# A change to a kernel

A Trainium2 kernel in Tile. Each change is traced through the code before it is run; then its result is given, and at the end why.

## The inputs

From the reference program:

~~~python
kernel_name = 'mk_cond_resid_d4_seqx_r4_20ee24'
~~~

The reference program's inputs, by name, type and shape:

~~~text
x: float32 [4, 512, 512]
cond_2048: float32 [4, 512]
L0_cond_W_emb: float32 [512, 1024]
L0_cond_b_emb: float32 [1024]
L0_cond_g_norm: float32 [512]
L0_cond_W_qkv: float32 [512, 1536]
L0_cond_g_q: float32 [32]
L0_cond_g_k: float32 [32]
L0_cond_W_out: float32 [512, 512]
L1_cond_W_ih: float32 [512, 1536]
L1_cond_W_hh: float32 [512, 1536]
L1_cond_b_ih: float32 [1536]
L1_cond_b_hh: float32 [1536]
L3_cond_b: float32 [512]
~~~

## The kernel

This version passes the check below. Parts that the changes do not touch are left out, as marked.

~~~python
from contextlib import ExitStack
import concourse.bass as bass
import concourse.tile as tile
from concourse import mybir
from concourse.masks import make_identity
F16 = mybir.dt.float16
F32 = mybir.dt.float32
I32 = mybir.dt.int32
AF = mybir.ActivationFunctionType
ALU = mybir.AluOpType
AX = mybir.AxisListType
ENG = mybir.EngineType
B, T, D, H = 4, 512, 512, 16
P = 128
NB = T // 32
# ... lines 16 to 19 left out
PE_SLOT = 1150
SLOT0, NS0 = 1300, 64
OFF2 = 120
WARM = 384
GI_T = 2
PR0 = {k: (-180, 2) for k in ("LK", "S", "TP", "AV")}
PR0["RL"] = (-140, 0)
PR = dict(LX=(86, 0), XH=(-226, 0), Q=(-27, 0), R=(-389, 0), ON=(-294, 0),
          TO=(-110, 0), WO=(-65, 0), GI=(-82, 0), C1=(489, 0),
# ... lines 29 to 35 stand in the diff
        self.name, self.deps, self.chunks, self.stages = name, list(deps), list(chunks), list(stages)
        self.acq, self.rel, self.settle = list(acq), list(rel), settle
        self.after = list(after)
        self.prio = prio
        self.ci = 0
        self.si = 0
        self.started = False
        self.pe_step = None
        self.next_stage = None
        self.done = None
        self.stage_lag = stage_lag or [1] * len(self.stages)
class Queue:
    def __init__(self, caps):
        self.free = dict(caps)
        self.pending = []
        self.step = 0
    def add(self, tasks):
        self.pending = sorted(self.pending + list(tasks), key=lambda t: t.prio)
    def _ready(self, t):
        return (all(d.done is not None and d.done <= self.step for d in t.deps)
                and all(d.started for d in t.after))
    def _start(self, t):
# ... lines 58 to 62 left out
        for tag in t.acq:
            need[tag] = need.get(tag, 0) + 1
        if any(self.free[tag] < n for tag, n in need.items()):
            return False
        for tag in t.acq:
# ... lines 68 to 70 left out
    def _finish_chunks(self, t):
        t.pe_step = self.step
        t.next_stage = self.step + (t.stage_lag[0] if t.stages else 0)
        if not t.stages:
            self._complete(t)
    def _complete(self, t):
        t.done = self.step + t.settle
        for tag in t.rel:
            self.free[tag] += 1
    def head(self, budget):
        left = dict(budget)
        for t in self.pending:
            if t.done is not None:
                continue
            if not t.chunks and not t.started and self._start(t):
                t.pe_step = self.step
                t.next_stage = self.step
                if not t.stages:
                    self._complete(t)
                    continue
            if t.started and t.ci >= len(t.chunks) and t.si < len(t.stages) and t.next_stage <= self.step:
                ops = t.stages[t.si]
                cost = {}
                for e, c, _ in ops:
                    cost[e] = cost.get(e, 0) + c
                if all(left.get(e, 1e9) >= c or left.get(e) == budget.get(e) for e, c in cost.items()):
# ... lines 97 to 101 left out
                    if t.si == len(t.stages):
# ... lines 103 to 106 left out
    def pe(self, budget):
        left = budget
        self.cols = 0
        for t in self.pending:
            if t.done is not None or t.ci >= len(t.chunks):
# ... lines 112 to 114 left out
            while t.ci < len(t.chunks) and t.chunks[t.ci][0] <= left:
                c, fn = t.chunks[t.ci]
                fn()
                left -= c
                self.cols += COLS.get(c, 512)
                t.ci += 1
            if t.ci == len(t.chunks):
# ... lines 122 to 124 left out
    def flush(self, until, budget=1e9, fill=None, hook={}):
        n = 0
        while not all(t.done is not None and t.done <= self.step for t in until):
            self.head({})
            used = self.pe(budget)
            if fill:
                fill(used)
            self.step += 1
            n += 1
            if n in hook:
                hook[n]()
            assert n < 10000, [t.name for t in until if t.done is None]
def body(ctx, tc, x, cond, W_emb, b_emb, g_norm, W_qkv, g_q, g_k, W_out, W_ih, W_hh, b_ih, b_hh, L3_b, out):
    nc = tc.nc
    PS = bass.MemoryType.PSUM
    cst = ctx.enter_context(tc.tile_pool(name="cst", bufs=1))
# ... lines 141 to 147 left out
    def pm(name):
        return pb.tile([P, 512], F32, name=name, tag="m", bufs=2)
    ident = cst.tile([P, P], F32, name="ident")
    make_identity(nc, ident)
    wsI = cst.tile([P, P], F32, name="wsI")
    nc.vector.tensor_scalar(wsI, ident, WS, 1.0, ALU.mult, ALU.mult)
    bones = cst.tile([P, 32], F32, name="bones")
    nc.vector.memset(bones, 0.0)
    nc.vector.tensor_reduce(bones[:, 0:4], ident.rearrange("p (q s) -> p q s", q=4), AX.X, ALU.add)
    brow = cst.tile([P, 1], F32, name="brow")
    nc.vector.tensor_reduce(brow, ident.rearrange("p (q s) -> p q s", q=4)[:, :, 4:8], AX.XY, ALU.add)
    rows = cst.tile([34, P], F32, name="rows")
    VT = cst.tile([P, 34], F32, name="VT")
    gnT, beT, l3T = VT[:, 0:4], VT[:, 4:12], VT[:, 12:16]
    condT = VT[:, 16:32].rearrange("p (b j) -> p j b", j=4)
    gkk = cst.tile([P, 1], F32, name="gkk")
    def load_rows():
        nc.sync.dma_start(rows[16:32, :], cond.rearrange("b (j p) -> (b j) p", p=P))
        nc.sync.dma_start(rows[0:4, :], g_norm.rearrange("(j p) -> j p", p=P))
        nc.sync.dma_start(rows[4:12, :], b_emb.rearrange("(j p) -> j p", p=P))
        nc.sync.dma_start(rows[12:16, :], L3_b.rearrange("(j p) -> j p", p=P))
        for n, g in ((32, g_q), (33, g_k)):
            nc.sync.dma_start(rows[n:n + 1, :].rearrange("o (q s) -> o q s", q=4),
                              g.unsqueeze(0).unsqueeze(0).to_broadcast([1, 4, 32]))
        pvt = pm("pvt")
        nc.tensor.transpose(pvt[:, 0:34], rows, ident[0:34, 0:34])
# ... lines 174 to 178 left out
    RS = cst.tile([P, NB], F32, name="RS")
    Whi = cst.tile([P, 4, 3, D], F16, name="Whi")
    Wlo = cst.tile([P, 4, 3, D], F16, name="Wlo")
    V = cst.tile([P, 16, D], F32, name="V")
    bias = cst.tile([P, 3, D], F32, name="bias")
    bhn = cst.tile([P, P], F32, name="bhn")
    zz = cst.tile([P, 512], F16, name="zz")
    ZT = [cst.tile([P, 2, 16, 4], F32, name=f"ZT{i}") for i in range(2)]
    D0 = [cst.tile([P, 16, 2], F32, name=f"D0{i}") for i in range(2)]
    BT = [cst.tile([P, 4, 8, 4], F16, name=f"BT{i}") for i in range(2)]
# ... lines 189 to 197 left out
    def keep_warm(n, to=None):
# ... lines 199 to 202 left out
    KD = drm.tile([2, 4, P, B, T], F16, name="KD")
    XD = [drm.tile([P, 2, 4, B, P], F16, name=f"XD{k}") for k in range(4)]
    WD = {n: drm.tile([P, 2, 4, D], F16, name=f"WD{n}") for n in ("o", "q", "r", "z", "n")}
    GD = [drm.tile([4, B, 32, 3, P], F32, name=f"GD{i}") for i in range(NB)]
# ... lines 207 to 233 left out
    EARLY = ("rt", "QS", "qh", "ql", "sq", "rv", "rq", "mx", "nb", "ls", "rqs", "nrq")
    ear = ctx.enter_context(tc.tile_pool(name="ear", bufs=1))
    def at(name, shape, dt=F32, bufs=1, tag=None):
        return (ear if name in EARLY else att).tile(shape, dt, name=name, tag=tag or name, bufs=bufs)
    def x_rows(i):
        return x[:, 32 * i:32 * i + 32, :]
    def load_x(i):
        xb = at("xb", [P, D], bufs=3)
        nc.sync.dma_start(xb, x_rows(i))
        return xb
    def transpose4(dst, src, js=range(4)):
        for j in js:
            nc.tensor.transpose(dst[:, 128 * j:128 * j + 128], src[:, 128 * j:128 * j + 128], ident)
    def ab(t):
        return t.rearrange("p j b -> p (j b)").unsqueeze(2).to_broadcast([P, 16, 32])
    def lt(name, shape, dt=F32, bufs=1, tag=None):
        return lat.tile(shape, dt, name=name, tag=tag or name, bufs=bufs)
    KSC, WSC = {}, {}
    def load_ks(c):
        ks = ksp.tile([96, 2, B, T], F16, name="KS", tag="KS", bufs=3)
        for part, src in ((0, 0), (1, 1), (2, 0)):
            nc.sync.dma_start(ks[32 * part:32 * part + 32],
                              KD[src, c // 2, 64 * (c % 2):64 * (c % 2) + 64].rearrange("(q d) b t -> d q b t", q=2))
        return ks
    WR = {}
    def load_w(n):
        WR[n] = lt(f"WR{n}", [P, 2, 4, D], F16)
# ... lines 261 to 267 stand in the diff
        s = {}
        def add(name, h=0, **k):
            pr = (PR0, PR1)[i] if i < 2 else PR
            p, dp = pr[name[:2] if name[:2] in pr else name[0]]
            t = Task(name, prio=100 * i + p + dp * h + (OFF2 if i == 2 and p < 0 else 0), **k)
            tl.append(t)
            return t
        def ldx():
            s["xb"] = load_x(i)
        def ldxh():
            XN_[i // 4] = at("xhl", [P, 2, 4, B, P], F16)
            nc.sync.dma_start(XN_[i // 4], XD[i // 4])
        if not first:
            LX = add(f"LX{i}", acq=[] if pre_q else ["xb"], stages=[[("DMA", 0, ldx)]], settle=3)
        if i == 2 or (i > 2 and i % 4 == 0):
            XT_[i // 4] = add(f"XH{i}", deps=[XT_[i // 4 - 1]] if i > 2 else [], acq=["xhl"], stages=[[("DMA", 0, ldxh)]], settle=4)
        def turn(dst, src, tag="m"):
            def piece(j):
                def f():
                    if j == 0:
                        s[dst] = pb.tile([P, 512], F32, name="pt_", tag=tag, bufs=2)
                    transpose4(s[dst], s[src], (j,))
# ... lines 290 to 292 left out
        def qch(j, part):
            def f():
                if j == 0 and part == 0:
                    s["pq"] = pm("pq")
                for n in range(2 * part, 2 * part + 2):
                        a, wi, k = MMS[n]
                        xa = s[("xh", "xl")[a]] if pre_q else XN_[i // 4][:, a]
                        xa = xa[:, k, :, 32 * (i % 4):32 * (i % 4) + 32]
                        o = s["pq"][:, 128 * j:128 * j + 128].rearrange("p (b t) -> p b t", b=4)
                        nc.tensor.matmul(o, (s["wq"] if pre_q else WR["q"])[:, wi, k, 128 * j:128 * j + 128], xa, start=(n == 0), stop=(n == 11))
            return f
        def qs0():
            s["qh"] = at("qh", [P, 4, P], F16)
            s["sq"] = at("sq", [P, 4, P])
            f4 = s["pq"].rearrange("p (j t) -> p j t", j=4)
            nc.scalar.activation(s["qh"], f4, AF.Copy, scale=IWS)
            nc.scalar.activation(s["sq"], f4, AF.Square, scale=IWS)
        def qs1():
            s["ql"] = at("ql", [P, 4, P], F16)
# ... lines 312 to 318 stand in the diff
                part, q = n // 4, n % 4
                src = ("qh", "qh", "ql")[part]
                nc.sync.dma_start(s["QS"][32 * part:32 * part + 32, :, q, :], s[src][32 * q:32 * q + 32])
        if not pre_q:
            Q = add(f"Q{i}", deps=[XT_[i // 4]] + last["R"], acq=["m", "q", "QS"], chunks=[(111, qch(j, u)) for j in range(4) for u in range(6)],
                    stages=[[("ACT", 960, qs0)], [("DVE", 600, qs1), ("DMA", 0, qs2)]], rel=["m"] + (["xhl"] if i % 4 == 3 else []))
        def rch():
            s["pr"] = pm("pr")
# ... lines 327 to 329 left out
        def rs0():
            v = at("rv", [P, 16])
            rt = at("rt", [P, 4, 32])
            nc.vector.transpose(rt.rearrange("p j r -> p (j r)"), s["pr"][:, 0:128])
            nc.vector.tensor_scalar(v.rearrange("p (j q) -> p j q", j=4), rt[:, :, 0:4], 1.0 / 32, EPS, ALU.mult, ALU.add)
            rq = at("rq", [P, 16])
            s["mx"] = at("mx", [P, 16], bufs=3)
            s["nb"] = at("nb", [P, 16], bufs=3)
            s["ls"] = at("ls", [P, 16], bufs=3)
# ... lines 339 to 342 left out
        def rs1():
            rq = s["rs"][0]
            s["rqs"] = at("rqs", [P, 16], bufs=3)
            nc.gpsimd.tensor_scalar(s["rqs"], rq, 1.0 / KS_SCALE, 1.0, ALU.mult, ALU.mult)
            s["nrq"] = at("nrq", [P, 16], bufs=3)
            nc.gpsimd.tensor_scalar(s["nrq"], rq, -1.0 / KS_SCALE, 1.0, ALU.mult, ALU.mult)
        if pre_q:
            R = Task(f"R{i}")
            R.started, R.done = True, 0
            for tag in ("xb", "QS", "L"):
                q_.free[tag] -= 1
        else:
            R = add(f"R{i}", deps=[Q], acq=["m", "L"], chunks=[(330, rch)], stages=[[("DVE", 410, rs0), ("Pool", 4800, lambda: None)]], rel=["m", "q"], settle=2)
        last["R"] = [R]
        s["ks"], s["PX"], s["PT"] = {}, {}, {}
        def ldk(j):
            def f():
                s["ks"][j] = load_ks(j)
# ... lines 361 to 366 left out
        def sch(j, q, u):
            def f():
                if u == 0:
                    s[("s", j, q)] = pb.tile([P, 512], F32, name="ps", tag="s", bufs=2)
                t = s[("s", j, q)]
                for b in (2 * u, 2 * u + 1):
                    nc.tensor.matmul(t[32 * b:32 * b + 32, :], s["QS"][:, j, q, 32 * b:32 * b + 32],
                                     s["ks"][2 * j + q // 2][:, q % 2, b, :], start=True, stop=True, skip_group_check=True)
            return f
        def smax(j, q):
            def f():
                h = 4 * j + q
                nc.vector.tensor_reduce(s["mx"][:, h:h + 1], s[("s", j, q)], AX.X, ALU.max)
                (nc.vector if first else nc.gpsimd).tensor_tensor(s["nb"][:, h:h + 1], s["mx"][:, h:h + 1], s["nrq"][:, h:h + 1], ALU.mult)
            return f
        def sexp(j, q):
            def f():
                h = 4 * j + q
                pe_ = at("PX", [P, D], bufs=4)
                s["PX"][h] = pe_
                nc.scalar.activation(pe_, s[("s", j, q)], AF.Exp, bias=s["nb"][:, h:h + 1], scale=s["rqs"][:, h:h + 1],
                                     accum_out=s["ls"][:, h:h + 1])
# ... lines 389 to 391 left out
                def f():
                    if j == 0:
                        s[("pt", h)] = pb.tile([P, 512], F32, name="ptp", tag="s" if ps else "m", bufs=2)
                    transpose4(s[("pt", h)], s["PX"][h], (j,))
                return f
            return [(109, piece(j)) for j in range(4)]
        def tps(h):
            def f():
                s["PT"][h] = at("PT", [P, 4, P], bufs=4)
                pt_ = s["PT"][h].rearrange("p k t -> p (k t)")
                if first and h % 2:
                    nc.vector.tensor_copy(pt_, s[("pt", h)])
                else:
                    nc.scalar.activation(pt_, s[("pt", h)], AF.Copy)
            return f
        def avch(h, kt):
            def f():
                if h == 0 and kt == 0:
                    s["po"] = pb.tile([P, 512], F32, name="po", tag="O", bufs=1)
                for b in range(B):
                    nc.tensor.matmul(s["po"][32 * b:32 * b + 32, 32 * h:32 * h + 32],
                                     s["PT"][h][:, kt, 32 * b:32 * b + 32], V[:, 4 * b + kt, 32 * h:32 * h + 32],
                                     start=(kt == 0), stop=(kt == 3), skip_group_check=True)
            return f
        for j in range(4):
            for q in range(4):
                h = 4 * j + q
                if q % 2 == 0:
                    lks[h // 2] = lk = add(f"LK{i}.{h}", h, acq=["KS"], stages=[[("DMA", 0, ldk(h // 2))]], settle=3)
                STask[h] = add(f"S{i}.{h}", h, deps=[R, lk], acq=["s", "P"], after=last["S"], chunks=[(138, sch(j, q, u)) for u in range(2)],
                               stages=[[("DVE", 600, smax(j, q)), ("Pool", 150, lambda: None)], [("ACT", 720, sexp(j, q))]],
                               rel=["s"] + (["KS"] if q % 2 == 1 else []), settle=int(first))
                last["S"] = [STask[h]]
                TPs[h] = add(f"TP{i}.{h}", h, deps=[STask[h]], after=last["TP"], acq=["m", "PT"], chunks=tpch(h),
                             stages=[[("ACT", 490, tps(h))]], rel=["m", "P"], settle=int(first))
                last["TP"] = [TPs[h]]
                dep = [TPs[h]] + ([prev_av] if prev_av else [])
                AVs[h] = add(f"AV{i}.{h}", h, deps=dep, chunks=[(137, avch(h, kt)) for kt in range(4)],
                             acq=["O"] if h == 0 else [], rel=["PT"])
                prev_av = AVs[h]
        def recip():
            s["rl"] = at("rl", [P, 16])
            nc.vector.reciprocal(s["rl"], s["ls"])
        def on():
            recip()
            rl = s["rl"]
            s["o"] = at("o", [P, D])
            nc.vector.tensor_tensor(s["o"].rearrange("p (h d) -> p h d", h=16), s["po"].rearrange("p (h d) -> p h d", h=16),
                                    rl.unsqueeze(2).to_broadcast([P, 16, 32]), ALU.mult)
        def tos():
            s["oh"] = at("oh", [P, 4, P], F16, tag="x1h")
            s["ol"] = at("ol", [P, 4, P], F16, tag="x1l")
            of = s["oh"].rearrange("p j t -> p (j t)")
            nc.scalar.activation(of, s["pto"], AF.Copy)
            nc.vector.tensor_tensor(s["ol"].rearrange("p j t -> p (j t)"), s["pto"], of, ALU.subtract)
        def resid(dst, j, start):
            J = slice(128 * j, 128 * j + 128)
            nc.tensor.matmul(dst[:, J], s["xb"][:, J], wsI, start=start, stop=False)
            nc.tensor.matmul(dst[:, J], s["o"][:, J], wsI, start=False, stop=False)
        def woch(j, part):
            def f():
                if j == 0 and part < 0:
                    s["pw"] = pm("pw")
                if part < 0:
                    resid(s["pw"], j, True)
                for n in range(max(2 * part, 0), 2 * part + 2):
                        a, wi, k = MMS[n]
                        xa = ("oh", "ol")[a]
                        nc.tensor.matmul(s["pw"][:, 128 * j:128 * j + 128], WR["o"][:, wi, k, 128 * j:128 * j + 128],
                                         s[xa][:, k, :], start=False, stop=(n == 11))
            return f
        def wos():
            X1[i] = lt("x1", [P, D], bufs=3)
            s["x1h"] = at("x1h", [P, 4, P], F16)
            nc.scalar.activation(s["x1h"].rearrange("p j t -> p (j t)"), s["pw"], AF.Copy, scale=IWS)
            nc.scalar.activation(X1[i], s["pw"], AF.Copy, scale=IWS)
        def wos1():
            s["x1l"] = at("x1l", [P, 4, P], F16)
            nc.vector.scalar_tensor_tensor(s["x1l"].rearrange("p j t -> p (j t)"), s["pw"], IWS,
                                           s["x1h"].rearrange("p j t -> p (j t)"), ALU.mult, ALU.subtract)
        def chain():
            ON = add(f"ON{i}", deps=[AVs[15]], acq=["o"], stages=[[("DVE", 800, on)]], stage_lag=[1], rel=["O", "QS", "L"])
            TO = add(f"TO{i}", deps=[ON], acq=["m"], chunks=turn("pto", "o"), stages=[[("ACT", 480, tos), ("DVE", 600, lambda: None)]], rel=["m"], settle=1)
            WO = add(f"WO{i}", deps=[TO, LX], acq=["m", "x1"], chunks=[(230 if u < 0 else 111, woch(j, u)) for j in range(4) for u in range(-1, 6)],
                     stages=[[("ACT", 960, wos)], [("DVE", 600, wos1)]], rel=["m", "xb", "o"], settle=1)
            gis = []
            for g, n in enumerate("rzn"):
                def gch(g, n, part):
                    def f():
                        if part == 0:
                            s["pgi" + n] = pm("pgi")
                        c = slice(256 * (part // 12), 256 * (part // 12) + 256)
                        a, wi, k = MMS[part % 12]
                        nc.tensor.matmul(s["pgi" + n][:, c], s[("x1h", "x1l")[a]][:, k, :], WR[n][:, wi, k, c],
                                         start=(part % 12 == 0), stop=(part % 12 == 11))
                    return f
                def gst(g, n):
                    def f():
                        gs = at("gs", [P, 4, P])
                        pj = "p (j q s) -> p q j s"
                        nc.vector.tensor_tensor(gs.rearrange("p q (j s) -> p q j s", j=4), s["pgi" + n].rearrange(pj, j=4, q=4),
                                                bias[:, g].rearrange(pj, j=4, q=4), ALU.add)
                        nc.sync.dma_start(GD[i][:, :, :, g, :].rearrange("q b t c -> (b t) q c"), gs)
                    return f
                gis.append(add(f"GI{i}{n}", deps=[WO], acq=["m", "gi"], chunks=[(108, gch(g, n, p)) for p in range(24)],
                               stages=[[("DVE", 600, gst(g, n))]], rel=["m", "gi"], settle=1))
        if first:
            add("RL0", deps=[STask[15]], stages=[[("DVE", 170, recip)]])
        else:
            chain()
        if not pre_q:
            return tl
        def qall(w, XHL):
            def f():
                s["wq"], (s["xh"], s["xl"]) = w, XHL[0]
                for j in range(4):
                    for u in range(6):
                        qch(j, u)()
            return f
# ... lines 511 to 517 stand in the diff
            for n in "orzn":
                load_w(n)
            nx["ldk"](2)()
            load_w("q")
            nx["lk"][2].started, nx["lk"][2].done = True, q_.step
            q_.free["KS"] -= 1
            rl = s["rl"]
            o = s["o"] = at("o", [P, D])
            pto, pw = pm("pto"), pm("pw")
            ohl = at("ohl", [P, 2, 4, P], F16, tag="xhl")
            oh, ol = ohl[:, 0], ohl[:, 1]
            for j in range(4):
                nc.vector.tensor_tensor(o[:, J[j]].rearrange("p (h d) -> p h d", h=4),
                                        s["po"][:, J[j]].rearrange("p (h d) -> p h d", h=4),
                                        rl[:, 4 * j:4 * j + 4].unsqueeze(2).to_broadcast([P, 4, 32]), ALU.mult)
            for j in range(4):
                nc.tensor.transpose(pto[:, J[j]], o[:, J[j]], ident)
            p4 = pto.rearrange("p (j t) -> p j t", j=4)
            nc.scalar.activation(oh, p4, AF.Copy)
# ... lines 537 to 541 left out
            q_.add(ahead)
            q_.flush(ahead)
            X1[i] = lt("x1", [P, D], bufs=3)
            xh, xl = at("x1h", [P, 4, P], F16), at("x1l", [P, 4, P], F16)
            def wo(j):
                resid(pw, j, True)
                for n, (a, wi, k) in enumerate(MMS[:4] + MMS[8:] + MMS[4:8]):
                    nc.tensor.matmul(pw[:, J[j]], WR["o"][:, wi, k, J[j]], (oh, ol)[a][:, k, :], start=False, stop=(n == 11))
            def x1(j):
                nc.scalar.activation(xh[:, j], pw[:, J[j]], AF.Copy, scale=IWS)
                nc.vector.scalar_tensor_tensor(xl[:, j], pw[:, J[j]], IWS, xh[:, j], ALU.mult, ALU.subtract)
                nc.scalar.activation(X1[i][:, J[j]], pw[:, J[j]], AF.Copy, scale=IWS)
            pg = {}
            def gik(k):
                for n in "rzn":
                    if k == 0:
                        pg[n] = pm("pgn") if n == "n" else pb.tile([P, 512], F32, name="pgi" + n, tag="s", bufs=2)
# ... lines 559 to 564 left out
            x1(0)
            av(0)
            wo(1)
            x1(1)
# ... lines 569 to 572 left out
            x1(2)
            wo(3)
            gik(1)
            x1(3)
# ... lines 577 to 580 left out
            for g, n in enumerate("rzn"):
                gs[n] = at("gs" + n, [P, 4, P], tag=("gs", "PT", "o")[g], bufs=(1, 4, 1)[g])
# ... lines 583 to 585 left out
            for tag in ("QS", "L", "xb"):
                q_.free[tag] += 1
            q_.free["x1"] -= 1
            q_.free["P"] += 3
            for n in range(3):
                for t in nx["heads"][n]:
                    t.started, t.done, t.ci = True, q_.step, len(t.chunks)
            return gs
        return dict(tasks=tl, q=qall, qs=qst, qd=qd, r=rch, rs=rs0, rsn=lambda: rsqrt_ops(*s["rs"], 16, ear, nc.vector),
# ... lines 595 to 597 left out
    with ExitStack() as pre_ctx:
        pre = pre_ctx.enter_context(tc.tile_pool(name="pre", bufs=1))
        pre_ctx.enter_context(tc.manual_schedule(engines={ENG.PE, ENG.DVE, ENG.Activation, ENG.Pool, ENG.SP}))
        def pt(name, shape, dt=F32, bufs=1, tag=None):
            return pre.tile(shape, dt, name=name, tag=tag or name, bufs=bufs)
        def stage(src):
            w = pt("wst", [P, 2, D], bufs=5)
# ... lines 605 to 611 left out
        def load_xp(i):
            XS[i] = pt("xp", [P, D], bufs=8)
# ... lines 614 to 621 left out
        def scale_shift():
            pss = pb.tile([P, 512], F32, name="pss", tag="O", bufs=1)
            nc.tensor.matmul(pss[:, 0:256], zz[:, 0:128], zz[:, 0:256], start=True, stop=True, skip_group_check=True)
            for k in range(4):
                for u in range(4):
                    nc.tensor.matmul(pss[32 * u:32 * u + 4, 0:256], condT[:, k, :],
                                     WE[k][:, u // 2, 256 * (u % 2):256 * (u % 2) + 256],
                                     start=False, stop=(k == 3), skip_group_check=True)
            sr = pt("junk", [P, D])[:, 0:256]
            nc.vector.tensor_copy(sr, pss[:, 0:256])
            pst = pb.tile([P, 512], F32, name="pst", tag="O", bufs=1)
            for v in range(2):
                nc.tensor.transpose(pst[:, 128 * v:128 * v + 128], sr[:, 128 * v:128 * v + 128], ident)
            ss = pt("ss", [P, 8, 4])
            nc.vector.tensor_tensor(ss.rearrange("p (u v) b -> p u v b", u=4),
                                    pst[:, 0:256].rearrange("p (v u r) -> p u v r", v=2, u=4)[:, :, :, 0:4],
                                    beT.rearrange("p (u v) -> p u v", u=4).unsqueeze(3).to_broadcast([P, 4, 2, 4]), ALU.add)
            nc.vector.scalar_tensor_tensor(AC, ss[:, 0:4, :], 1.0, gnT.unsqueeze(2).to_broadcast([P, 4, 4]),
# ... lines 640 to 642 left out
        def x_sq(kt, c):
            if c == 0:
                sq_[kt] = pt("ssq", [P, 4], bufs=2)
            junk = pt("junk", [P, D])
# ... lines 647 to 653 left out
        def x_newton(kt):
            v = pt("ssv", [P, 4], bufs=2)
            nc.vector.tensor_scalar(v, sq_[kt], 1.0 / D, EPS, ALU.mult, ALU.add)
            gens.append(rsqrt_ops(RS[:, 4 * kt:4 * kt + 4], v, 4, pre, nc.vector))
        YS, PY, XN, XHL = {}, {}, {}, {}
        def x_y(i):
            YS[i] = XS[i]
            nc.scalar.activation(YS[i], XS[i], AF.Copy, scale=RS[:, i:i + 1])
        def x_t(i, tag=None):
            PY[i] = pb.tile([P, 512], F32, name="py", tag=tag, bufs=2 if tag == "s" else 1) if tag else pm("py")
            transpose4(PY[i], YS[i])
        def x_n(i, e):
            kt = i // 4
            if i % 4 == 0:
                XHL[kt] = (pt("XH", [P, 4, B, P], F16, bufs=2), pt("XL", [P, 4, B, P], F16, bufs=2))
            XN[i] = pt("xnp", [P, D], bufs=4)
# ... lines 670 to 676 left out
        def x_hl(i, e):
            kt, c = i // 4, i % 4
            xm4 = XN[i].rearrange("p (j b t) -> p j b t", j=4, b=4)
            XH, XL = XHL[kt]
            nc.scalar.activation(XH[:, :, :, 32 * c:32 * c + 32], xm4, AF.Copy)
# ... lines 682 to 691 left out
        WKV = pt("WKV", [P, 2, 4, 2, D], F16)
        for i in range(4, 8):
            load_xp(i)
        def kv_split(k):
            nc.scalar.activation(WKV[:, 0, k], W4[k], AF.Copy, scale=WS)
# ... lines 697 to 715 left out
            def f(w):
                if n == "q":
                    o = wq[:, :, 2 * m:2 * m + 2]
                else:
                    o = pt("wsp", [P, 2, 2, D], F16, bufs=2)
                nc.scalar.activation(o[:, 0], w, AF.Copy, scale=WS)
                nc.vector.scalar_tensor_tensor(o[:, 1], w, WS, o[:, 0], ALU.mult, ALU.subtract)
                if n == "q":
                    return [(WD[n][:, :, 2 * m + k, :], o[:, :, k]) for k in range(2)]
                return [(WD[n][:, :, 2 * m:2 * m + 2, :], o)]
            return rows_2k(src, c0, m), f
        def ih(gates, k, scale):
            def f(w):
                o = pt("wsp", [P, 2, 2, D], F16, bufs=2)
                nc.scalar.activation(o[:, 0], w, AF.Copy, scale=scale)
                nc.vector.scalar_tensor_tensor(o[:, 1], w, scale, o[:, 0], ALU.mult, ALU.subtract)
                if len(gates) == 2:
                    return [(WD[g][:, :, k, :], o[:, :, u, :]) for u, g in enumerate(gates)]
                return [(WD[gates][:, :, 2 * k:2 * k + 2, :], o)]
            return (rows_k(W_ih, 0, k) if len(gates) == 2 else rows_2k(W_ih, 1024, k)), f
        def hh(g, k):
            def f(w):
                ks = slice(k, k + 1) if g == 0 else slice(2 * k, 2 * k + 2)
                gs = slice(0, 2) if g == 0 else slice(2, 3)
                hi, lo = (v[:, ks, gs].rearrange("p k g c -> p (k g) c") for v in (Whi, Wlo))
                nc.scalar.activation(hi, w, AF.Copy, scale=WS)
                nc.vector.scalar_tensor_tensor(lo, w, WS, hi, ALU.mult, ALU.subtract)
                return []
            return (rows_k(W_hh, 0, k) if g == 0 else rows_2k(W_hh, 1024, k)), f
        def gate_bias(g):
            def f(w):
                nc.scalar.activation(bias[:, g], w[:, 0], AF.Copy, scale=WS if g < 2 else 2 * WS)
                nc.vector.scalar_tensor_tensor(bias[:, g], w[:, 1], WS, bias[:, g], ALU.mult, ALU.add)
                if g == 2:
                    for qq in range(4):
                        r = slice(32 * qq, 32 * qq + 32)
                        nc.gpsimd.tensor_scalar(bhn[r, :].rearrange("p (j s) -> p j s", j=4),
                                                w[r, 1].rearrange("p (j q s) -> p q j s", j=4, q=4)[:, qq],
                                                brow[r], WS, ALU.mult, ALU.mult)
                return []
# ... lines 756 to 759 left out
        wq = V[:, 3:16:4, :].bitcast(F16).rearrange("p k (w c) -> p w k c", w=2)
        def later_load(n):
# ... lines 762 to 764 left out
            w = pt("wst", [P, 2, D], bufs=5)
            for u, srcv in enumerate((b_ih, b_hh)):
                nc.sync.dma_start(w[:, u], srcv[512 * src:512 * src + 512].unsqueeze(0).to_broadcast([P, 512]))
# ... lines 768 to 771 left out
        def proj(v, kt, b):
            p = pb.tile([P, 512], F32, name="pkv", tag="s", bufs=2)
            XH, XL = XHL[kt]
# ... lines 775 to 780 left out
        def k_evac(p, kt, b):
            def f():
                if b == 0:
                    KV4[kt] = pt("kv4", [P, 4, 16], bufs=2)
                kr = pt("Kr", [P, D], bufs=7)
                KV4[kt, b] = kr
                nc.scalar.activation(kr, p, AF.Copy, scale=IWS)
                sk = pt("sk", [P, D])
                nc.gpsimd.tensor_tensor(sk, kr, kr, ALU.mult)
                KV4[kt, b, "s"] = sk
            return f
        def k_red(kt, b):
            def f():
                nc.vector.tensor_reduce(KV4[kt][:, b], KV4[kt, b, "s"].rearrange("p (h d) -> p h d", h=16), AX.X, ALU.add)
            return f
        def k_newton(kt):
            def f():
                kw = pt("kw", [P, 64], bufs=1)
                nc.vector.tensor_scalar(kw, KV4[kt].rearrange("p b h -> p (b h)"), 1.0 / 32, EPS, ALU.mult, ALU.add)
                rk = pt("rk", [P, 64], bufs=2)
                gens.append(rsqrt_ops(rk, kw, 64, pre, nc.vector))
                KV4[kt, "r"] = rk
            return f
        def k_norm(kt, b):
            def f():
                kn = pt("kn", [P, D], bufs=2)
                KV4[kt, b, "n"] = kn
                nc.vector.tensor_tensor(kn.rearrange("p (h d) -> p h d", h=16),
                                        KV4[kt, b].rearrange("p (h d) -> p h d", h=16),
                                        KV4[kt, "r"][:, 16 * b:16 * b + 16].unsqueeze(2).to_broadcast([P, 16, 32]), ALU.mult)
            return f
        def k_t(kt, b):
            def f():
                KV4[kt, b, "t"] = pm("pkt")
                transpose4(KV4[kt, b, "t"], KV4[kt, b, "n"])
            return f
        def k_out(kt, b):
            def f():
                K12 = pt("K12", [P, 2, 4, P], F16, bufs=3)
                p3 = KV4[kt, b, "t"].rearrange("p (j t) -> p j t", j=4)
                nc.scalar.activation(K12[:, 0], p3, AF.Copy, scale=gkk)
                nc.vector.scalar_tensor_tensor(K12[:, 1], p3, gkk, K12[:, 0], ALU.mult, ALU.subtract)
                KV4[kt, b, "o"] = K12
            return f
        def k_store(kt, b):
            def f():
                for part in range(2):
                    nc.sync.dma_start(KD[part, :, :, b, 128 * kt:128 * kt + 128].rearrange("j p t -> p j t"),
                                      KV4[kt, b, "o"][:, part])
            return f
        def v_evac(p, kt, b):
            def f():
                nc.scalar.activation(V[:, 4 * b + kt, :], p, AF.Copy, scale=IWS)
# ... lines 834 to 839 left out
        for kt in range(4):
            g0 = KPOS[kt]
            if kt > 0:
# ... lines 843 to 849 left out
                for c in range(4):
                    on(vec, h0 + 1 + c, lambda i=i0 + c: x_y(i))
                    on(tr, h0 + 2 + c, lambda i=i0 + c: x_t(i, "O"))
# ... lines 853 to 898 left out
                fn()
            if g < 32:
                v, kt, b = ORDER[g]
                ev = (v_evac if v else k_evac)(p, kt, b)
    ksp = ctx.enter_context(tc.tile_pool(name="ksp", bufs=1, reuse_waits="tile"))
    att = ctx.enter_context(tc.tile_pool(name="att", bufs=1, reuse_waits="tile"))
    lat = ctx.enter_context(tc.tile_pool(name="lat", bufs=1, reuse_waits="tile"))
    def scan_constants():
# ... lines 907 to 922 stand in the diff
        need[1] = [t for t in need[1] if t not in ahead + late]
        q_.add(need[0] + ahead)
        q_.flush(need[0] + ahead, 1300, lambda used: keep_warm(max(0, int((800 - used) / 160))), {8: scan_constants})
        gs0 = bts[0]["tail"](bts[1], late)
    for i in range(1, NB):
        if i > 1:
            need[i] = block_tasks(i)
        q_.add(need[i])
    wk = ctx.enter_context(tc.tile_pool(name="wk", bufs=3))
# ... lines 932 to 937 left out
    def dup(v):
        return v.rearrange("p (k b) -> p k b", k=4).unsqueeze(2).to_broadcast([P, 4, 2, 4])
    def seed_first(t, y):
# ... lines 941 to 945 left out
        for qq in range(4 * y):
            r = 32 * qq
            nc.tensor.matmul(Y[r:r + 32, :], ident[:, r:r + 32], bhn, start=True, stop=True, skip_group_check=True)
# ... lines 949 to 952 left out
    def seedX(t):
        nc.scalar.activation(X.rearrange("p (g c) -> p g c", g=2), G[(t // 4) % 2][:, t % 4, 0:2, :], AF.Copy)
    def seedY(t):
        nc.scalar.activation(Y, G[(t // 4) % 2][:, t % 4, 2, :], AF.Copy)
    def prep(A, HS, t):
        Bt = BT[t % 2]
        HH = wk.tile([P, 16], F32, name="HH", tag="HH")
        nc.vector.tensor_tensor(Bt[:, :, 0:4:2, :], dup(HS[:, :, 1]), dup(A[:, :, 1]), ALU.subtract)
# ... lines 961 to 1013 stand in the diff
    nc.vector.tensor_copy(HS[:, :, 1].rearrange("p (j b) -> p j b", j=4), condT)
    A = wk.tile([P, 16, 2], F16, name="A", tag="A")
    nc.vector.tensor_copy(A, HS)
    with tc.manual_schedule(engines={ENG.PE, ENG.DVE, ENG.Activation, ENG.Pool, ENG.SP}):
        seed_first(0, 0)
        Bt, HH = prep(A, HS, 0)
        due = None
# ... lines 1021 to 1030 stand in the diff
                q_.flush(need[due // 8])
                load_g(due)
                due = None
            elif due and due % 8:
                load_g(due)
                due = None
            q_.head(dict(DVE=DVE_B, ACT=ACT_B, Pool=POOL_B))
            def mm(dst, lhs, M, W, k, cols):
                for qq in range(4):
                    nc.tensor.matmul(dst[32 * qq:32 * qq + M, :], lhs, W[:, k, cols].rearrange("p g (j q s) -> p q g j s", j=4, q=4)[:, qq], start=False, stop=True,
                                     skip_group_check=True)
            for k in range(4):
                mm(X, A[:, 4 * k:4 * k + 4, 1], 4, Wlo, k, slice(0, 2))
            for k in range(4):
                mm(X, Bt[:, k, 0:2, :].rearrange("p s b -> p (s b)"), 8, Whi, k, slice(0, 2))
            if t == 0:
                seed_first(0, 1)
            for k in range(4):
                mm(Y, Bt[:, k, 4:8].rearrange("p s b -> p (s b)"), 16, Wlo, k, slice(2, 3))
            for k in range(4):
                mm(Y, Bt[:, k, 0:4].rearrange("p s b -> p (s b)"), 16, Whi, k, slice(2, 3))
            TX = wk.tile([P, 8, 32], F32, name="TX", tag="TX", bufs=1)
            nc.vector.transpose(TX.rearrange("p a r -> p (a r)"), X)
            S = wk.tile([P, 64], F32, name="S", tag="S", bufs=1)[:, 0:32]
            nc.vector.tensor_tensor(S.rearrange("p (a b) -> p a b", a=8), TX[:, :, 0:4], TX[:, :, 4:8], ALU.add)
# ... lines 1056 to 1058 left out
            nc.scalar.activation(d0[:, :, 1], zt[:, 1, :, 2], AF.Copy, scale=-0.5, bias=0.5)
            D1 = wk.tile([P, 16, 2], F32, name="D1", tag="D1")
            An = wk.tile([P, 16, 2], F16, name="A", tag="A")
            HSn = wk.tile([P, 16, 2], F32, name="HS", tag="HS")
# ... lines 1063 to 1067 left out
            if 1 < t + 1 < T:
                seedY(t + 1)
            if t == 0:
                seed_first(1, 0)
                seed_first(1, 1)
            q_.pe(SLOT0 if t < NS0 else PE_SLOT)
            keep_warm(-(-(WARM - q_.cols) // 384), pm("warm")[:, 0:384] if q_.free["m"] else None)
            nc.vector.tensor_tensor_scan(f(An), f(d0), f(D1), 0.0, ALU.mult, ALU.add)
            nc.vector.tensor_tensor_scan(f(HSn), f(d0), f(D1), 0.0, ALU.mult, ALU.add)
# ... lines 1077 to 1084 stand in the diff
        q_.flush(ct)
_INS = ["x", "cond_2048", "L0_cond_W_emb", "L0_cond_b_emb", "L0_cond_g_norm", "L0_cond_W_qkv", "L0_cond_g_q",
        "L0_cond_g_k", "L0_cond_W_out", "L1_cond_W_ih", "L1_cond_W_hh", "L1_cond_b_ih", "L1_cond_b_hh", "L3_cond_b"]
def kernel(**inputs):
    import numpy as np
    import concourse.bacc as bacc
    from concourse.bass_utils import run_bass_kernel_spmd
    arrays = {n: np.ascontiguousarray(np.asarray(inputs[n])) for n in _INS}
    nc = bacc.Bacc("TRN2", target_bir_lowering=False, num_devices=1, dynamic_dma_scratch_size=256)
    args = [nc.dram_tensor(f"in_{n}_dram", a.shape, mybir.dt.from_np(a.dtype), kind="ExternalInput").ap()
            for n, a in arrays.items()]
    args.append(nc.dram_tensor("out_0_dram", (B, T, D), F32, kind="ExternalOutput").ap())
# ... lines 1097 to 1103 left out
~~~

## The check

Each version is built for the chip and then run in the instruction-level simulator with its race detector on. The run must end, and the outputs must be finite and agree with the reference within bounds. A version can fail by a data race, a semaphore race, a deadlock, NaN or inf, wrong values, a read of memory that it has not written, or a refusal by the build. The simulator fills memory that was never written with NaN and refuses most reads of bytes that still belong to an earlier tile. Tile gives a tile its slot at its first write; tiles of one tag take their slots in the order in which the code first writes them, while other ready work may be reordered; a deadlock over slots is found when the kernel is built.

## Change 1, to the kernel above

~~~diff
--- before.py
+++ after.py
@@ -29,7 +29,7 @@
           TX=(245, 0), LK=(159, 1.1), S=(4, 4.8), TP=(52, 4.7), AV=(115, 2.6))
 PR1 = dict(PR, ON=(305, 0), TO=(-313, 0), WO=(-28, 0), GI=(-131, 0),
            LK=(128, 0.3), S=(67, 5.1), TP=(100, 6.1), AV=(-432, 6.6))
-COLS = {230: 256, 138: 192, 137: 64, 109: 128, 330: 128, 111: 256, 108: 256}
+COLS = {218: 256, 219: 256, 230: 256, 138: 192, 137: 64, 109: 128, 330: 128, 111: 256, 108: 256}
 DVE_B, ACT_B, POOL_B = 1130, 1900, 3300
 class Task:
     def __init__(self, name, deps=(), chunks=(), stages=(), acq=(), rel=(), settle=0, stage_lag=None, after=(), prio=0):
@@ -261,7 +261,7 @@
         nc.sync.dma_start(WR[n], WD[n])
     X1, XN_, XT_ = {}, {}, {}
     last = dict(S=[], TP=[], R=[])
-    q_ = Queue(dict(m=2, s=2, O=1, P=4, PT=4, xb=3, xhl=1, QS=3, q=1, KS=3, o=1, gi=1, x1=3, L=3))
+    q_ = Queue(dict(m=2, s=2, O=1, P=4, PT=4, xb=3, xhl=1, QS=2, q=1, KS=3, o=1, gi=1, x1=3, L=3))
     def block_tasks(i):
         first, pre_q = i == 0, i < 2
         tl = []
@@ -312,7 +312,7 @@
             f4 = s["pq"].rearrange("p (j t) -> p j t", j=4)
             nc.vector.scalar_tensor_tensor(s["ql"], f4, IWS, s["qh"], ALU.mult, ALU.subtract)
         def qs2():
-            s["QS"] = at("QS", [96, 4, 4, P], F16, bufs=3)
+            s["QS"] = at("QS", [96, 4, 4, P], F16, bufs=2)
             qd(0, 12)
         def qd(n0, n1):
             for n in range(n0, n1):
@@ -511,7 +511,7 @@
         def qst():
             qs0()
             qs1()
-            s["QS"] = at("QS", [96, 4, 4, P], F16, bufs=3)
+            s["QS"] = at("QS", [96, 4, 4, P], F16, bufs=2)
         def tail(nx, ahead):
             J = [slice(128 * j, 128 * j + 128) for j in range(4)]
             s["xb"] = load_x(i)
@@ -907,16 +907,18 @@
         for g in G:
             nc.gpsimd.memset(g, 0.0)
             nc.gpsimd.tensor_scalar(g[:, :, 2, :], bhn.unsqueeze(1).to_broadcast([P, 4, P]), 1.0, 1.0, ALU.mult, ALU.mult)
-        for tl_ in (x2b[1], x3b[1]):
-            nc.gpsimd.memset(tl_, 0.0)
+        for tl_ in (x2b[0], x3b):
+            nc.gpsimd.memset(tl_[:, :, 0:3, :], 0.0)
         for v, m in ((sel, 1), (selY, 2)):
             nc.gpsimd.memset(v, 0.0)
             nc.gpsimd.tensor_scalar(v[:, :, 4 * m:4 * m + 4], ident.rearrange("p (b t) -> p t b", b=4)[:, 0:2, :], 1.0, 1.0,
                                     ALU.mult, ALU.mult)
     sel, selY = lt("sel", [P, 2, 8]), lt("selY", [P, 2, 12])
     G = [lt(f"G{i}", [P, 4, 3, P]) for i in range(2)]
-    x2b = [lt(f"x2b{i}", [P, 16, 35]) for i in range(2)]
-    x3b = [lt(f"x3b{i}", [P, 16, 35]) for i in range(2)]
+    x2b = [lt(f"x2b{i}", [P, 4, 35, 4]) for i in range(2)]
+    x3b = lt("x3b", [P, 4, 35, 4])
+    DG = lt("DG", [P, 4, 4, P])
+    w31 = lt("w31", [P, 4])
     with tc.manual_schedule(engines={ENG.PE, ENG.DVE, ENG.Activation, ENG.Pool, ENG.SP}):
         ahead = [t for t in need[1] if t.name in ("LK1.0", "S1.0", "S1.1", "LK1.2", "S1.2")]
         late = [t for t in need[1] if t.name == "S1.3"]
@@ -961,53 +963,51 @@
         nc.scalar.activation(Bt[:, :, 1:8:2, :], A[:, :, 1].rearrange("p (k b) -> p k b", k=4).unsqueeze(2).to_broadcast([P, 4, 4, 4]), AF.Copy)
         nc.scalar.activation(HH, HS[:, :, 1], AF.Copy, scale=0.5)
         return Bt, HH
-    HSB = {}
+    def diag(j, k):
+        def f():
+            if j == 0 and k == 0:
+                nc.gpsimd.tensor_scalar(w31, condT[:, :, 3], 1.0, 1.0, ALU.mult, ALU.add)
+            nc.gpsimd.tensor_scalar(DG[:, j, k, :], ident, condT[:, j, k:k + 1] if k < 3 else w31[:, j:j + 1], 1.0, ALU.mult, ALU.mult)
+        return f
+    DGT = Task("DG", prio=0, stages=[[("Pool", 400, diag(j, k))] for j in range(4) for k in range(4)], settle=1)
     def conv_tasks(i):
         s = {}
-        a, pa = x2b[i % 2], x2b[(i + 1) % 2]
-        c, pc = x3b[i % 2], x3b[(i + 1) % 2]
-        def f0():
-            e = nc.gpsimd
-            e.tensor_scalar(a[:, :, 0:3], pa[:, :, 32:35], 1.0, 1.0, ALU.mult, ALU.mult)
-            e.tensor_scalar(c[:, :, 0:3], pc[:, :, 32:35], 1.0, 1.0, ALU.mult, ALU.mult)
-            e.tensor_tensor(a[:, :, 3:35], X1[i].rearrange("p (a t) -> p a t", t=32),
-                            HSB[i].rearrange("p (a t) -> p a t", t=32), ALU.add)
-        def taps(which, jp, ks):
-            def g():
-                for k in ks:
-                    for j in (2 * jp, 2 * jp + 1):
-                        J = slice(4 * j, 4 * j + 4)
-                        if which == 0:
-                            nc.vector.scalar_tensor_tensor(c[:, J, 3:35], a[:, J, k:k + 32], condT[:, j, k:k + 1],
-                                                           a[:, J, 3:35] if k == 0 else c[:, J, 3:35], ALU.mult, ALU.add)
-                        else:
-                            x4 = s["x4"].rearrange("p (a t) -> p a t", t=32)
-                            nc.vector.scalar_tensor_tensor(x4[:, J, :], c[:, J, k:k + 32], condT[:, j, k:k + 1],
-                                                           x4[:, J, :], ALU.mult, ALU.add)
-            return g
-        def f1():
-            s["x4"] = lt("x4", [P, D])
-            x4 = s["x4"].rearrange("p (a t) -> p a t", t=32)
-            for j in range(4):
-                J = slice(4 * j, 4 * j + 4)
-                nc.gpsimd.tensor_scalar(x4[:, J, :], c[:, J, 3:35], 1.0, l3T[:, j:j + 1], ALU.mult, ALU.add)
-        def conv(w):
-            return [[("DVE", 526, taps(w, jp, (k,)))] for jp in range(2) for k in range(4)]
-        C1 = Task(f"C1{i}", prio=100 * i + PR["C1"][0], stages=[[("Pool", 1600, f0)]] + conv(0) + [[("Pool", 1100, f1)]] + conv(1),
-                  acq=["cv"], rel=["x1"])
-        def toc(j):
-            def f():
-                if j == 0:
+        a, c = x2b[i % 2], x3b
+        def first_(j, kk):
+            def f():
+                if j == 0 and kk == 0:
+                    s["pc"] = pm("pc")
+                for k in (kk, kk + 1):
+                    nc.tensor.matmul(s["pc"][:, 128 * j:128 * j + 128], DG[:, j, k, :], a[:, j, k:k + 32, :].rearrange("p t b -> p (t b)"),
+                                     start=(k == 0), stop=(k == 3))
+            return f
+        def evac():
+            if i > 0:
+                nc.gpsimd.tensor_scalar(c[:, :, 0:3, :], c[:, :, 32:35, :], 1.0, 1.0, ALU.mult, ALU.mult)
+            nc.scalar.activation(c[:, :, 3:35, :].rearrange("p j t b -> p j (t b)"), s["pc"].rearrange("p (j n) -> p j n", j=4), AF.Copy)
+        def second(j, kk):
+            def f():
+                if j == 0 and kk == 0:
                     s["px4"] = pm("px4")
-                transpose4(s["px4"], s["x4"], (j,))
+                o = s["px4"][:, 128 * j:128 * j + 128]
+                if kk == 0:
+                    nc.tensor.matmul(o, ident[0:34, 12 + j:13 + j].to_broadcast([34, P]), rows, start=True, stop=False)
+                for k in (kk, kk + 1):
+                    nc.tensor.matmul(o, c[:, j, k:k + 32, :].rearrange("p t b -> p (t b)"), DG[:, j, k, :], start=False, stop=(k == 3))
             return f
         def tos():
-            ob = lt("ob", [P, D], tag="x4")
+            ob = lt("ob", [P, D])
             nc.scalar.activation(ob, s["px4"], AF.Copy)
-            nc.sync.dma_start(out[:, 32 * i:32 * i + 32, :], ob)
-        TX = Task(f"TX{i}", prio=100 * i + PR["TX"][0], deps=[C1], acq=["m"], chunks=[(109, toc(j)) for j in range(4)], stages=[[("ACT", 480, tos)]], rel=["m", "cv"])
-        return [C1, TX]
+            nc.sync.dma_start(out[:, 32 * i:32 * i + 32, :].rearrange("b t d -> t b d"), ob)
+        parts = [(j, kk) for j in range(4) for kk in (0, 2)]
+        C1 = Task(f"C1{i}", prio=100 * i + PR["C1"][0], deps=[DGT], acq=["m", "cv"], chunks=[(218, first_(*u)) for u in parts],
+                  stages=[[("ACT", 480, evac)]], rel=["m", "x1"], settle=1)
+        C2 = Task(f"TX{i}", prio=100 * i + PR["TX"][0], deps=[C1], acq=["m"], chunks=[(219, second(*u)) for u in parts],
+                  stages=[[("ACT", 480, tos)]], rel=["m", "cv"])
+        return [C1, C2]
     q_.free["cv"] = 1
+    q_.add([DGT])
+    CT = {}
     load_g(0)
     HS = wk.tile([P, 16, 2], F32, name="HS", tag="HS")
     nc.vector.memset(HS, 0.0)
@@ -1021,10 +1021,10 @@
         for t in range(T):
             i = t // 32
             zt, d0 = ZT[t % 2], D0[t % 2]
-            if t % 32 == 0:
-                HSB[i] = lt("hsb", [P, D], bufs=2)
-                if i > 0:
-                    q_.add(conv_tasks(i - 1))
+            if t % 32 == 0 and i > 0:
+                q_.flush(CT.get(i - 2, []))
+                CT[i - 1] = conv_tasks(i - 1)
+                q_.add(CT[i - 1])
             if t % 4 == 0 and t + 4 < T:
                 due = t // 4 + 1
             if due and due % 8 == 0 and (t % 4 == GI_T or all(u.done is not None and u.done <= q_.step for u in need[due // 8])):
@@ -1077,8 +1077,10 @@
             A, HS = An, HSn
             if t + 1 < T:
                 Bt, HH = prep(A, HS, t + 1)
-            nc.gpsimd.tensor_scalar(HSB[i].rearrange("p (a t) -> p a t", t=32)[:, :, t % 32], HS[:, :, 1], 1.0, 1.0,
-                                    ALU.mult, ALU.mult)
+            nc.gpsimd.tensor_tensor(x2b[i % 2][:, :, 3 + t % 32, :], X1[i].rearrange("p (j b t) -> p j b t", j=4, b=4)[:, :, :, t % 32],
+                                    HS[:, :, 1].rearrange("p (j b) -> p j b", j=4), ALU.add)
+            if t % 32 == 31 and i + 1 < NB:
+                nc.gpsimd.tensor_scalar(x2b[(i + 1) % 2][:, :, 0:3, :], x2b[i % 2][:, :, 32:35, :], 1.0, 1.0, ALU.mult, ALU.mult)
             q_.step += 1
         ct = conv_tasks(NB - 1)
         q_.add(ct)
~~~

### Trace

1. Hunks in order.
 - `COLS` gains 218 and 219.
 - Token `QS` goes 3→2, and the tag's `bufs` goes 3→2 in `qs2` and `qst`.
 - `scan_constants` zeroes rows 0:3 of `x2b[0]` and of a single `x3b`.
 - `x2b` becomes [P,4,35,4] in (j,t,b) order, and `DG` [P,4,4,P] and `w31` [P,4] are new.
 - `HSB` and `x4` go.
 - `diag`/`DGT` build diagonal tap matrices on Pool.
 - `conv_tasks` becomes two PE convolutions through two `m` banks, and the output DMA is regrouped.
 - The t loop flushes `CT[i-2]`, adds the conv tasks, writes x2 every step and copies history at t%32==31.

2. QS tokens. Blocks 0 and 1 are `pre_q`, and each does `q_.free[tag] -= 1`, so QS goes 2→0. `tail` returns block 0's and `ON1` releases block 1's. Q2 takes the first and Q3 waits for ON1. ON1 does not depend on Q3, so no cycle forms. Tile slots match the tokens: the third QS tile is first written after block 0's last S task was issued in `tail`. Closed.

3. Space. Freed: one QS buffer, 4·4·128·2 = 4096 B; two hsb, 4096 B; one x3b, 16·35·4 = 2240 B. `ob` replaces `x4` at 2048 B. Added: DG, 16·128·4 = 8192 B, and a tiny w31. The sum shrinks by about 2 KB.

4. DG values. `w31 = condT[:, :, 3]*1 + 1` folds the old `a[:, J, 3:35]` residual into tap 3. `DG[:, j, k, :] = ident * condT[:, j, k:k+1]` is a diagonal. Operands are SBUF fp32 on Pool, with a [P,1] scalar. w31 is written before its first use at j=0,k=3, and Tile orders the read. DGT has no chunks, so `head` starts it; at 400 a stage it ends long before t=32. C1 carries `deps=[DGT]`.

5. First convolution. lhsT is DG[:,j,k,:] and rhs is 32·4 = 128 contiguous columns from row k, so out[p,(t b)] = w_k·x2[t+k-3]. Could `start=(k == 0)` for j=1 spoil j=0 in the same bank? `parts` runs (0,0),(0,2),(1,0): j=0 has had all four taps before j=1 starts. The Trainium skill says a first matmul clears written bits over the bank, not data. The finished columns survive.

6. `evac`. For i=0, rows 0:3 of x3b are the memset zeros. For i>0, Pool copies 32:35 to 0:3, then ACT overwrites 3:35, whose source tail that copy read; Tile orders this write after the read. Block i-1's second matmuls read the old contents earlier: C1 needs `cv`, which only TX(i-1) releases on completion.

7. Second convolution. The bias matmul has K=34: `ident[0:34, 12+j:13+j]` broadcast to 128 columns is one-hot at row 12+j, so every output row receives `rows[12+j]`, which is L3_b's j-th 128 channels. All 34 rows are loaded, so no NaN enters the sum. The step-0 stationary operand keeps partitions in dim 0. Then lhsT = c (128 rows in t,b order) and rhs = DG give [(t b), channel]. That is already the output orientation, so dropping the transposes is right. `rearrange("b t d -> t b d")` matches partition 4t+b. Evacuation is one ACT copy into SBUF, and the DMA leaves from SBUF.

8. Per-step x2. At t=0, row 3 = X1[0] column (j,b,0) plus HS; at t=17, row 20; at t=31, row 34. X1's columns are (j b t), as the old `a=16,t=32` view had them. Is X1[i] written this early? Earlier code read it only at 32(i+1). X1[0] comes from `tail`. For i≥1, `q_.flush(need[due // 8])` runs by t=32i-2, and need[i] contains WO{i}, which assigns X1[i]. The x1 token stays held until C1{i}, added after the last read, so the slot cannot go early.

9. x2 history. At t=31, `x2b[1][0:3] = x2b[0][32:35]`, after row 34 was written. Block 1 therefore has rows 0:3 before C1 reads them.

10. Does that copy hit live data? At t=63 the copy writes x2b[0][0:3], which C1{0}'s taps k<3 read. C1{0} was added at t=32, and `q_.flush(CT.get(0))` runs only at t=64, one iteration after the copy. If C1{0}'s matmuls were not yet issued by t=63, they would read block 1's tail and give wrong values without any race. Correctness here rests on C1 being issued within its 32 steps.

11. Likelihood of that. C1{0} has prio 489; block 3's S, TP and AV lie at 304 to 454, so they go first. PE cost per block: S 4416, TP 6976, AV 8768, Q 2664, R 330, TO 436, WO 3584, GI 7776, conv 3496, about 38450, against 32·1300 = 41600 up to t=64 and 32·1150 = 36800 after. PE is therefore tight. C1 needs only one free `m` and 8·218 = 1744. `m` becomes free when TP stalls on PT=4: TP of the next block fills PT while AV waits for `O`, which ON releases a step after AV{..}.15. Such a stall occurs about once per block, before that block's WO and GI and hence before the flush at 32i-2. Once C1 holds an `m`, TP is limited to about one head per step. The flush at 32i-2 also issues with budget 1e9. This favours C1 in time but does not prove it; the start test in `pe` (lines 112 to 114) is left out.

12. Writes at row 3 and above in block i come after the flush of CT[i-2], so they are guarded. The last ones: C1{15} is added after the loop and waits for `cv` from TX14; `q_.flush(ct)` drains both. No cycle is seen: TX needs one `m`, and C1 has released its own.

13. Weighing. Arithmetic, layouts, tokens and space hold. The riskiest access is the history copy at t%32==31, placed before its guard `q_.flush(CT.get(i - 2, []))`; only the schedule closes it, through the PT/O stall and the 1e9-budget flush. If it fails, it fails as wrong values. A pass is forecast as somewhat more likely.

Verdict before the run: it passes the check (chance of passing: 62 in 100).

### Result

The version passed the check.

## Why change 1 passed

A near version read memory that it had not written, or went out of bounds:

~~~text
RuntimeError: Attempt to read data for sbuf tensor x3b_1755 (id: 332) accessed memory that's potentially conflicting with
  - kv4_1299 (line 602, 
~~~

From that version to this one:

~~~diff
--- before.py
+++ after.py
@@ -983,5 +983,6 @@
             return f
         def evac():
-            nc.gpsimd.tensor_scalar(c[:, :, 0:3, :], c[:, :, 32:35, :], 1.0, 1.0, ALU.mult, ALU.mult)
+            if i > 0:
+                nc.gpsimd.tensor_scalar(c[:, :, 0:3, :], c[:, :, 32:35, :], 1.0, 1.0, ALU.mult, ALU.mult)
             nc.scalar.activation(c[:, :, 3:35, :].rearrange("p j t b -> p j (t b)"), s["pc"].rearrange("p (j n) -> p j n", j=4), AF.Copy)
         def second(j, kk):
~~~

The new `evac` carries the second convolution's history inside one buffer: `nc.gpsimd.tensor_scalar(c[:, :, 0:3, :], c[:, :, 32:35, :], ...)` runs before ACT writes `c[:, :, 3:35, :]`. At i = 0 no earlier block has filled rows 32:35. `scan_constants` zeroes only `tl_[:, :, 0:3, :]` of `x3b`, so those source rows hold nothing written under that name. The guard `if i > 0:` skips the copy on that trip and leaves the memset zeros as history. For i > 0, rows 32:35 come from block i-1's ACT write.

The near version differed only by lacking that guard. Its message names a read of `x3b` conflicting with `kv4`. That is a tile of the `pre` pool, whose bytes `x3b` very likely took over. The deciding rule is the checker's: it refuses most reads of bytes still belonging to an earlier tile, and this copy's read is one of them.

The kernel before the change was protected differently: its history came from the other buffer, `pc[:, :, 32:35]`, and `for tl_ in (x2b[1], x3b[1]):` zeroed that buffer whole.

On a chip. No chip run of this version is shown, and a pass in the simulator leaves that open.

The trace in hindsight. The forecast was right. Step 6 decided it: it takes i = 0 as "the memset zeros" and the copy only for i > 0, though it never says that rows 32:35 are unwritten at i = 0, and step 13 ranks another access as riskiest.

Step 2 is false in "block 0's last S task was issued in `tail`": `tail` already reads `rl = s["rl"]`, which `RL0` sets after `STask[15]`, so that task ended before `tail`.

The block sum recounts to 38446 against 41600 and 36800. Step 11's PT/O stall and `m` rate are estimates, and the start test is left out. The result settles the doubt of steps 10 and 11 for the simulated schedule: the history copy did not spoil a pending convolution's values.

To carry over. When two alternating history buffers are merged into one and the zeroing shrinks to the history rows, check the first trip: the rows the carry copy reads must have been written, or the copy must be skipped.
